# A change to a kernel

A Trainium2 kernel in Tile. Each change is traced through the code before it is run; then its result is given, and at the end why.

## The inputs

The reference program's inputs, by name, type and shape:

~~~text
x: float32 [8192, 32]
src: int32 [262144]
dst: int32 [262144]
edge_attr_32: float32 [262144, 32]
edge_attr_4: float32 [262144, 4]
edge_type_64: int32 [262144]
edge_weight: float32 [262144]
L0_gnn_weight: float32 [64, 32, 32]
L3_gnn_W1: float32 [32, 64]
L3_gnn_b1: float32 [64]
L3_gnn_W2: float32 [64, 256]
L3_gnn_b2: float32 [256]
L3_gnn_si_w0: float32 [8, 8]
L3_gnn_si_w1: float32 [8, 8]
~~~

## The kernel

This version passes the check below.

~~~python
from contextlib import ExitStack
import numpy as np
import concourse.bacc as bacc
import concourse.bass as bass
import concourse.tile as tile
from concourse import mybir
from concourse._compat import with_exitstack
from concourse.bass_utils import run_bass_kernel_spmd
from concourse.masks import make_identity
FP = mybir.dt.float32
BF = mybir.dt.bfloat16
I32 = mybir.dt.int32
AF = mybir.ActivationFunctionType
OP = mybir.AluOpType
AX = mybir.AxisListType
PSUM = bass.MemoryType.PSUM
DRAM = bass.MemoryType.DRAM
P = 128
N = 8192
E = 262144
D = 32
R = 64
NB = N // P
NC = E // P
TG = 4
GE = TG * P
NPAD = NB * GE
NSLOT = E + NPAD
NG = NSLOT // GE
SG = 8
NSG = NG // SG
ST = SG * TG
NT = NSLOT // P
W = 40
BC = 16
CH = 64
CC = 512
NCC = P * D // CC
EPS = 1e-5
ALPHA = 0.25
C110 = 1.0 / np.sqrt(3.0)
SI = 1.0 / np.sqrt(8.0)
@with_exitstack
def gnn_kernel(ctx: ExitStack, tc, x, src, dst, ea32, ea4, et, ew, w0, w1, b1, w2, si, out):
    nc = tc.nc
    V, A, G, T = nc.vector, nc.scalar, nc.gpsimd, nc.tensor
    dram = ctx.enter_context(tc.tile_pool(name="dram", bufs=1, space=DRAM))
    const = ctx.enter_context(tc.tile_pool(name="const", bufs=1))
    recs = dram.tile([NSLOT, W], FP, name="recs")
    ytab = dram.tile([N * R, D], FP, name="ytab")
    xtabs = [dram.tile([N, D], FP, name=f"xtab{i}") for i in range(3)]
    parts = [dram.tile([NG, P, D], FP, name=f"parts{i}") for i in range(4)]
    ident = const.tile([P, P], FP, name="ident")
    make_identity(nc, ident)
    iota_n = const.tile([P, P], FP, name="iota_n")
    G.iota(iota_n, pattern=[[1, P]], base=0, channel_multiplier=0, allow_small_or_imprecise_dtypes=True)
    iota_p = const.tile([P, 1], FP, name="iota_p")
    G.iota(iota_p, pattern=[[0, 1]], base=0, channel_multiplier=1, allow_small_or_imprecise_dtypes=True)
    eps = const.tile([P, 1], FP, name="eps")
    V.memset(eps, EPS)
    ones_f = const.tile([P, P], FP, name="ones_f")
    V.memset(ones_f, 1.0)
    gsel = const.tile([P, 5, NB], FP, name="gsel")
    with ExitStack() as ph:
        big = ph.enter_context(tc.tile_pool(name="big", bufs=1))
        wk = ph.enter_context(tc.tile_pool(name="wk", bufs=2))
        rp = ph.enter_context(tc.tile_pool(name="rp", bufs=3))
        ps = ph.enter_context(tc.tile_pool(name="ps", bufs=1, space=PSUM))
        dst_i = big.tile([P, NC], I32, name="dst_i")
        nc.sync.dma_start(dst_i, dst.rearrange("(p c) -> p c", p=P))
        src_i = big.tile([P, NC], I32, name="src_i")
        A.dma_start(src_i, src.rearrange("(p c) -> p c", p=P))
        et_i = big.tile([P, NC], I32, name="et_i")
        A.dma_start(et_i, et.rearrange("(p c) -> p c", p=P))
        ew_s = big.tile([P, NC], FP, name="ew_s")
        nc.sync.dma_start(ew_s, ew.rearrange("(p c) -> p c", p=P))
        bk_i = big.tile([P, NC], I32, name="bk_i")
        V.tensor_scalar(bk_i, dst_i, 7, None, op0=OP.arith_shift_right)
        bk = big.tile([P, NC], BF, name="bk")
        V.tensor_copy(bk, bk_i)
        lo_i = big.tile([P, NC], I32, name="lo_i")
        V.tensor_scalar(lo_i, dst_i, 127, None, op0=OP.bitwise_and)
        cnt = big.tile([P, NB], FP, name="cnt")
        for b in range(NB):
            eq = wk.tile([P, NC], BF, name="eq")
            V.tensor_scalar(eq, bk, float(b), None, op0=OP.is_equal, op1=OP.add, accum_out=cnt[:, b:b + 1])
        upper = big.tile([P, P], FP, name="upper")
        V.tensor_scalar(upper, iota_n, iota_p, None, op0=OP.is_gt)
        upper_b = big.tile([P, P], BF, name="upper_b")
        V.tensor_copy(upper_b, upper)
        ones_b = big.tile([P, P], BF, name="ones_b")
        V.memset(ones_b, 1.0)
        def groups_of(shape, n, name):
            i = big.tile(shape, I32, name=name + "_i")
            V.tensor_scalar(i, n, float(GE - 1), None, op0=OP.add)
            j = big.tile(shape, I32, name=name + "_j")
            V.tensor_scalar(j, i, GE.bit_length() - 1, None, op0=OP.arith_shift_right)
            f = big.tile(shape, FP, name=name)
            V.tensor_copy(f, j)
            return f
        nb_ps = ps.tile([NB, P], FP, name="pa")
        T.matmul(nb_ps, cnt, ones_f, start=True, stop=True)
        pg = groups_of([NB, P], nb_ps, "pg")
        gs_ps = ps.tile([P, NB], FP, name="pa")
        T.matmul(gs_ps, pg, upper[:NB, :NB], start=True, stop=True)
        gstart = big.tile([P, NB], FP, name="gstart")
        V.tensor_copy(gstart, gs_ps)
        ge_ps = ps.tile([P, NB], FP, name="pa")
        T.matmul(ge_ps, pg, ident[:NB, :NB], start=True, stop=True)
        gend = big.tile([P, NB], FP, name="gend")
        V.tensor_add(gend, gstart, ge_ps)
        gid = big.tile([P, 5], FP, name="gid")
        G.iota(gid, pattern=[[P, 5]], base=0, channel_multiplier=1, allow_small_or_imprecise_dtypes=True)
        for c in range(5):
            lt = big.tile([P, NB], FP, name="lt")
            V.tensor_scalar(lt, gend, gid[:, c:c + 1], None, op0=OP.is_gt)
            V.scalar_tensor_tensor(gsel[:, c, :], gstart, gid[:, c:c + 1], lt, op0=OP.is_le, op1=OP.mult)
        nn_ps = ps.tile([P, 1], FP, name="pa")
        cnt2 = big.tile([P, NB, 2], FP, name="cnt2")
        V.tensor_copy(cnt2, cnt[:, :, None].to_broadcast([P, NB, 2]))
        T.matmul(nn_ps, cnt2.rearrange("p b h -> p (b h)"), ones_f[:, :1], start=True, stop=True)
        pn = big.tile([P, 2], FP, name="pn")
        V.tensor_copy(pn[:, 1:2], nn_ps)
        pgc = groups_of([P, 1], pn[:, 1:2], "pgc")
        V.tensor_copy(pn[:, 0:1], pgc)
        half = big.tile([P, NB, 2], FP, name="half")
        G.iota(half, pattern=[[2, NB], [0, 2]], base=0, channel_multiplier=0, allow_small_or_imprecise_dtypes=True)
        par_i = big.tile([P, 1], I32, name="par_i")
        G.iota(par_i, pattern=[[0, 1]], base=0, channel_multiplier=1)
        par_j = big.tile([P, 1], I32, name="par_j")
        V.tensor_scalar(par_j, par_i, 1, None, op0=OP.bitwise_and)
        par = big.tile([P, 1], FP, name="par")
        V.tensor_copy(par, par_j)
        even = big.tile([P, 1], FP, name="even")
        V.tensor_scalar(even, par, -1.0, 1.0, op0=OP.mult, op1=OP.add)
        m2 = big.tile([P, P], FP, name="m2")
        V.tensor_scalar(m2, half.rearrange("p b h -> p (b h)"), iota_p, even, op0=OP.is_gt, op1=OP.mult)
        pre_ps = ps.tile([P, 2], FP, name="pa")
        T.matmul(pre_ps, m2, pn, start=True, stop=True)
        pre = big.tile([P, 2], FP, name="pre")
        V.tensor_copy(pre, pre_ps)
        tot_ps = ps.tile([P, 1], FP, name="pa")
        T.matmul(tot_ps, even.to_broadcast([P, P]), pn[:, 0:1], start=True, stop=True)
        sc = big.tile([P, 8], FP, name="sc")
        s_ = lambda k: sc[:, k:k + 1]
        V.tensor_scalar(s_(0), pre[:, 0:1], float(GE), pn[:, 1:2], op0=OP.mult, op1=OP.add)
        V.tensor_scalar(s_(1), pn[:, 0:1], float(GE), pn[:, 1:2], op0=OP.mult, op1=OP.subtract)
        bix = big.tile([P, 1], FP, name="bix")
        V.tensor_sub(bix, iota_p, par)
        V.tensor_scalar(s_(2), bix, float(GE // 2), pre[:, 1:2], op0=OP.mult, op1=OP.add)
        V.tensor_sub(s_(3), tot_ps, pre[:, 0:1])
        V.tensor_scalar(s_(4), s_(3), float(GE), s_(2), op0=OP.mult, op1=OP.add)
        V.tensor_sub(s_(5), s_(4), s_(1))
        V.tensor_sub(s_(6), s_(0), s_(5))
        half_ge = GE // 2
        jv = big.tile([P, half_ge], FP, name="jv")
        G.iota(jv, pattern=[[1, half_ge]], base=0, channel_multiplier=0, allow_small_or_imprecise_dtypes=True)
        V.tensor_scalar(s_(7), par, float(half_ge), None, op0=OP.mult)
        jw = big.tile([P, half_ge], FP, name="jw")
        V.tensor_scalar(jw, jv, s_(7), None, op0=OP.add)
        used = big.tile([P, half_ge], FP, name="used")
        V.tensor_scalar(used, jw, s_(1), s_(6), op0=OP.is_lt, op1=OP.mult)
        ppos = big.tile([P, half_ge], I32, name="ppos")
        V.scalar_tensor_tensor(ppos, jw, s_(5), used, op0=OP.add, op1=OP.add)
        prec = big.tile([P, W], FP, name="prec")
        V.memset(prec, 0.0)
        V.memset(prec[:, 2:3], float(P))
        def scatter(pos, rec):
            st = G.indirect_dma_start(
                out=recs[:, :], out_offset=bass.IndirectOffsetOnAxis(ap=pos, axis=0), in_=rec, in_offset=None)
            tc.declare_no_dep(st.ins, group="recs", reason="each edge has a row of its own")
            tc.add_to_no_dep_group("recs", st.ins)
        iota_b = big.tile([P, NB, BC], BF, name="iota_b")
        G.iota(iota_b, pattern=[[1, NB], [0, BC]], base=0, channel_multiplier=0, allow_small_or_imprecise_dtypes=True)
        before = big.tile([P, BC, BC], BF, name="before")
        V.tensor_tensor(before, iota_n[:, :BC, None].to_broadcast([P, BC, BC]),
                        iota_n[:, None, :BC].to_broadcast([P, BC, BC]), op=OP.is_gt)
        w0_s = big.tile([D, R * D], FP, name="w0_s")
        nc.sync.dma_start(w0_s, w0)
        x_t = big.tile([P, NB, D], FP, name="x_t")
        A.dma_start(x_t, x.rearrange("(j p) d -> p j d", p=P))
        def table(j):
            tp = ps.tile([D, P], FP, name="pt")
            T.transpose(tp, x_t[:, j, :], ident)
            xT = wk.tile([D, P], FP, name="xT")
            A.activation(xT, tp, AF.Copy)
            yp = ps.tile([P, R * D], FP, name="py")
            for k in range(4):
                T.matmul(yp[:, k * 512:(k + 1) * 512], xT, w0_s[:, k * 512:(k + 1) * 512], start=True, stop=True)
            ys = wk.tile([P, R * D], FP, name="ys")
            A.activation(ys, yp, AF.Copy)
            nc.sync.dma_start(ytab[j * P * R:(j + 1) * P * R, :].rearrange("(p r) d -> p (r d)", p=P), ys)
        run = wk.tile([P, NB], FP, name="run")
        V.tensor_scalar(run, gstart, float(GE), None, op0=OP.mult)
        ea32_v = ea32.rearrange("(p c) d -> p c d", p=P)
        ea4_v = ea4.rearrange("(p c) d -> p c d", p=P)
        for ch in range(NC // CH):
            cs = slice(ch * CH, (ch + 1) * CH)
            e32 = rp.tile([P, CH, D], FP, name="e32", bufs=2)
            nc.sync.dma_start(e32, ea32_v[:, cs, :])
            e4 = rp.tile([P, CH, 4], FP, name="e4", bufs=2)
            A.dma_start(e4, ea4_v[:, cs, :])
            rec = rp.tile([P, CH, W], FP, name="rec")
            A.activation(rec[:, :, 8:], e32, AF.Copy)
            A.activation(rec[:, :, 4:8], e4, AF.Copy)
            A.activation(rec[:, :, 3], ew_s[:, cs], AF.Copy)
            A.activation(rec[:, :, 2], lo_i[:, cs], AF.Copy)
            V.tensor_copy(rec[:, :, 0], src_i[:, cs])
            V.scalar_tensor_tensor(rec[:, :, 1], src_i[:, cs], float(R), et_i[:, cs], op0=OP.mult, op1=OP.add)
            nk = CH // BC
            bkc = bk[:, cs].rearrange("p (k c) -> p k c", c=BC)
            pw = wk.tile([P, nk, BC, BC], BF, name="pw")
            for k in range(nk):
                V.tensor_tensor(pw[:, k], bkc[:, k, :, None].to_broadcast([P, BC, BC]),
                                bkc[:, k, None, :].to_broadcast([P, BC, BC]), op=OP.is_equal)
            V.tensor_tensor(pw.rearrange("p k a b -> p k (a b)"), pw.rearrange("p k a b -> p k (a b)"),
                            before.rearrange("p a b -> p (a b)")[:, None, :].to_broadcast([P, nk, BC * BC]), op=OP.mult)
            pos = wk.tile([P, nk, BC], FP, name="pos")
            V.tensor_reduce(pos, pw, AX.X, OP.add)
            sel = wk.tile([P, nk, BC], FP, name="sel")
            for k in range(nk):
                oh = wk.tile([P, NB, BC], BF, name="oh")
                V.tensor_tensor(oh, iota_b, bkc[:, k, None, :].to_broadcast([P, NB, BC]), op=OP.is_equal)
                s = wk.tile([P, NB], BF, name="s")
                with nc.allow_low_precision(reason="whole numbers up to 16"):
                    V.tensor_reduce(s, oh, AX.X, OP.add)
                pp = ps.tile([P, 2, NB], FP, name="pp", bufs=2)
                T.matmul(pp[:, 0], upper_b, s, start=True, stop=True)
                T.matmul(pp[:, 1], ones_b, s, start=True, stop=True)
                base = wk.tile([P, NB], FP, name="base")
                V.tensor_add(base, run, pp[:, 0])
                nrun = wk.tile([P, NB], FP, name="run")
                V.tensor_add(nrun, run, pp[:, 1])
                run = nrun
                pr = wk.tile([P, NB, BC], FP, name="pr")
                V.tensor_tensor(pr, oh, base[:, :, None].to_broadcast([P, NB, BC]), op=OP.mult)
                V.tensor_reduce(sel[:, k], pr.rearrange("p b c -> p c b"), AX.X, OP.add)
            posi = wk.tile([P, CH], I32, name="posi", bufs=3)
            V.tensor_add(posi, pos.rearrange("p k c -> p (k c)"), sel.rearrange("p k c -> p (k c)"))
            for c in range(CH):
                scatter(posi[:, c:c + 1], rec[:, c, :])
            for k in range(2):
                table(2 * ch + k)
        for k in range(half_ge):
            scatter(ppos[:, k:k + 1], prec)
    keep = ctx.enter_context(tc.tile_pool(name="keep", bufs=1))
    meta = keep.tile([P, NT, 4], FP, name="meta")
    xa = keep.tile([NB, P * D], FP, name="xa")
    xb = keep.tile([NB, P * D], FP, name="xb")
    nc.sync.dma_start(xa, x.rearrange("(b n) d -> b (n d)", b=NB))
    recs_v = recs.rearrange("(g p t) w -> p g (t w)", p=P, t=TG)
    def gather(dest, table, idx):
        G.indirect_dma_start(out=dest, out_offset=None, in_=table,
                             in_offset=bass.IndirectOffsetOnAxis(ap=idx, axis=0))
    def layer(l, table, x_in, x_out):
        with ExitStack() as ph:
            sb = ph.enter_context(tc.tile_pool(name=f"sb{l}", bufs=2))
            pst = ph.enter_context(tc.tile_pool(name=f"ps{l}", bufs=1, space=PSUM))
            if l == 3:
                w1_s = sb.tile([P, TG, 64], FP, name="w1_s", bufs=1)
                V.memset(w1_s, 0.0)
                for t in range(TG):
                    nc.sync.dma_start(w1_s[t * D:(t + 1) * D, t, :], w1)
                b1_s = sb.tile([64, 1], FP, name="b1_s", bufs=1)
                nc.sync.dma_start(b1_s, b1)
                w2_s = sb.tile([65, 256], FP, name="w2_s", bufs=1)
                nc.sync.dma_start(w2_s, w2)
                hts = []
                for k in range(3):
                    h = sb.tile([65, TG, P], FP, name=f"h{k}", bufs=1)
                    V.memset(h[64:65], 1.0)
                    hts.append(h)
            for g in range(NSG):
                ts = slice(g * ST, (g + 1) * ST)
                gs = slice(g * SG, (g + 1) * SG)
                if l in (0, 3):
                    rc = sb.tile([P, ST, W], FP, name="rc", bufs=3)
                    nc.sync.dma_start(rc.rearrange("p (g t) w -> p g (t w)", g=SG), recs_v[:, gs, :])
                if l == 0:
                    V.tensor_copy(meta[:, ts, :], rc[:, :, 0:4])
                idx = sb.tile([P, ST], I32, name="idx", bufs=3)
                V.tensor_copy(idx, meta[:, ts, 1 if l == 0 else 0])
                xg = sb.tile([P, ST, D], FP, name="xg", bufs=3)
                for t in range(ST):
                    gather(xg[:, t, :], table[:, :], idx[:, t:t + 1])
                if l == 1:
                    msg = sb.tile([P, ST, D], FP, name="msg")
                    V.tensor_tensor(msg, xg, meta[:, ts, 3:4].to_broadcast([P, ST, D]), op=OP.mult)
                elif l == 3:
                    msg = edge_products(sb, pst, g, rc, xg, w1_s, b1_s, w2_s, hts)
                else:
                    msg = xg
                agg = pst.tile([P, SG, D], FP, name="agg", bufs=2)
                for q in range(SG):
                    oh = sb.tile([P, TG, P], FP, name="oh", bufs=4)
                    t0 = g * ST + q * TG
                    V.tensor_tensor(oh, iota_n[:, None, :].to_broadcast([P, TG, P]),
                                    meta[:, t0:t0 + TG, 2:3].to_broadcast([P, TG, P]), op=OP.is_equal)
                    for t in range(TG):
                        T.matmul(agg[:, q, :], oh[:, t, :], msg[:, q * TG + t, :], start=(t == 0), stop=(t == TG - 1))
                ag = sb.tile([P, SG, D], FP, name="ag")
                A.activation(ag, agg, AF.Copy)
                A.dma_start(parts[l][gs].rearrange("g n d -> n g d"), ag)
        with ExitStack() as ph:
            sb = ph.enter_context(tc.tile_pool(name=f"ln{l}", bufs=2))
            pst = ph.enter_context(tc.tile_pool(name=f"lnps{l}", bufs=2, space=PSUM))
            pv = parts[l].rearrange("g n d -> g (n d)")
            if l == 3:
                si_s = sb.tile([P, P], FP, name="si_s", bufs=1)
                V.memset(si_s, 0.0)
                for q in range(4):
                    nc.sync.dma_start(si_s[q * D:(q + 1) * D, q * D:(q + 1) * D], si)
                sis = sb.tile([P, P], FP, name="sis", bufs=1)
                V.tensor_scalar(sis, si_s, float(SI), None, op0=OP.mult)
            for c in range(NCC):
                cs = slice(c * CC, (c + 1) * CC)
                nn = CC // D
                pt = sb.tile([P, 5, CC], FP, name="pt")
                nc.sync.dma_start(pt[:, 0:4, :], pv[0:4 * P, cs].rearrange("(a p) f -> p a f", p=P))
                A.dma_start(pt[0:NG - 4 * P, 4, :], pv[4 * P:, cs])
                acc = pst.tile([NB, CC], FP, name="acc")
                for a in range(5):
                    k = P if a < 4 else NG - 4 * P
                    T.matmul(acc, gsel[:k, a, :], pt[:k, a, :], start=(a == 0), stop=(a == 4))
                y = sb.tile([NB, nn, D], FP, name="y")
                yf = y.rearrange("b n d -> b (n d)")
                V.tensor_add(yf, acc, x_in[:, cs])
                if l == 3:
                    xt_p = pst.tile([P, 4, NB], FP, name="xt_p")
                    for q in range(4):
                        T.transpose(xt_p[:, q, :], x_in[:, c * CC + q * P:c * CC + (q + 1) * P], ident[:NB, :NB])
                    xt = sb.tile([P, 4, NB], FP, name="xt")
                    A.activation(xt, xt_p, AF.Copy)
                    sip = pst.tile([NB, CC], FP, name="sip")
                    for q in range(4):
                        T.matmul(sip[:, q * P:(q + 1) * P], xt[:, q, :], sis, start=True, stop=True)
                    V.tensor_add(yf, yf, sip)
                st = sb.tile([NB, 4, nn], FP, name="st")
                V.tensor_reduce(st[:, 0], y, AX.X, OP.add)
                V.tensor_scalar(st[:, 1], st[:, 0], 1.0 / D, None, op0=OP.mult)
                yc = sb.tile([NB, nn, D], FP, name="yc")
                V.tensor_sub(yc, y, st[:, 1, :, None].to_broadcast([NB, nn, D]))
                sq = sb.tile([NB, nn, D], FP, name="sq")
                A.activation(sq, yc, AF.Square)
                V.tensor_reduce(st[:, 2], sq, AX.X, OP.add)
                sd = sb.tile([NB, nn], FP, name="sd")
                A.activation(sd, st[:, 2], AF.Sqrt, bias=eps[:NB], scale=1.0 / D)
                V.reciprocal(st[:, 3], sd)
                xo = x_out[:, cs].rearrange("b (n d) -> b n d", d=D)
                V.tensor_tensor(xo, yc, st[:, 3, :, None].to_broadcast([NB, nn, D]), op=OP.mult)
                where = out if l == 3 else xtabs[l]
                A.dma_start(where.rearrange("(b n) d -> b (n d)", b=NB)[:, cs], x_out[:, cs])
    def edge_products(sb, pst, g, rc, xg, w1_s, b1_s, w2_s, hts):
        sh = sb.tile([P, ST, 4], FP, name="sh")
        V.tensor_scalar(sh, rc[:, :, 4:8], ALPHA, None, op0=OP.mult)
        shc = sb.tile([P, ST, 3], FP, name="shc")
        V.tensor_scalar(shc, rc[:, :, 5:8], float(ALPHA * C110), None, op0=OP.mult)
        v = xg[:, :, 8:].rearrange("p t (i m) -> p t i m", m=3)
        a0 = sb.tile([P, ST, 16], FP, name="a0")
        V.tensor_tensor(a0[:, :, 0:8], xg[:, :, 0:8], sh[:, :, 0:1].to_broadcast([P, ST, 8]), op=OP.mult)
        vs = sb.tile([P, ST, 8, 3], FP, name="vs")
        V.tensor_tensor(vs, v, shc[:, :, None, :].to_broadcast([P, ST, 8, 3]), op=OP.mult)
        V.tensor_reduce(a0[:, :, 8:16], vs, AX.X, OP.add)
        vm = sb.tile([P, ST, 3, 8], FP, name="vm")
        V.tensor_tensor(vm.rearrange("p t m i -> p t (m i)").rearrange("p t (m i) -> p t i m", i=8), v,
                        sh[:, :, None, 0:1].to_broadcast([P, ST, 8, 3]), op=OP.mult)
        msg = sb.tile([P, ST, D], FP, name="msg")
        red = sb.tile([P, ST, 4, 8], FP, name="red")
        ea = sb.tile([P, ST * D], FP, name="ea")
        A.activation(ea.rearrange("p (t f) -> p t f", f=D), rc[:, :, 8:], AF.Copy)
        for q in range(SG):
            qs = slice(q * TG, (q + 1) * TG)
            ef_p = pst.tile([P, P], FP, name="ef_p")
            T.transpose(ef_p, ea[:, q * P:(q + 1) * P], ident)
            ef = sb.tile([P, P], FP, name="ef")
            A.activation(ef, ef_p, AF.Copy)
            h_p = pst.tile([64, TG, P], FP, name="h_p")
            for t in range(TG):
                T.matmul(h_p[:, t, :], w1_s[:, t, :], ef, start=True, stop=True)
            h = hts[(g * SG + q) % len(hts)]
            A.activation(h[0:64], h_p, AF.Relu, bias=b1_s)
            w_p = pst.tile([P, TG, 256], FP, name="w_p", bufs=2)
            for t in range(TG):
                T.matmul(w_p[:, t, :], h[:, t, :], w2_s, start=True, stop=True)
            p0 = sb.tile([P, TG, 8, 16], FP, name="p0")
            V.tensor_tensor(p0, w_p[:, :, 0:128].rearrange("p t (o k) -> p t o k", k=16),
                            a0[:, qs, None, :].to_broadcast([P, TG, 8, 16]), op=OP.mult)
            V.tensor_reduce(msg[:, qs, 0:8], p0, AX.X, OP.add)
            p1 = sb.tile([P, TG, 4, 64], FP, name="p1")
            V.tensor_tensor(p1[:, :, 0].rearrange("p t (o i) -> p t o i", i=8),
                            w_p[:, :, 128:192].rearrange("p t (o i) -> p t o i", i=8),
                            xg[:, qs, None, 0:8].to_broadcast([P, TG, 8, 8]), op=OP.mult)
            for m in range(3):
                V.tensor_tensor(p1[:, :, 1 + m].rearrange("p t (o i) -> p t o i", i=8),
                                w_p[:, :, 192:256].rearrange("p t (o i) -> p t o i", i=8),
                                vm[:, qs, m, None, :].to_broadcast([P, TG, 8, 8]), op=OP.mult)
            V.tensor_reduce(red[:, qs], p1.rearrange("p t k (o i) -> p t (k o) i", i=8), AX.X, OP.add)
        tm = sb.tile([P, ST, 8, 3], FP, name="tm")
        V.tensor_tensor(tm, red[:, :, 0, :, None].to_broadcast([P, ST, 8, 3]),
                        sh[:, :, None, 1:4].to_broadcast([P, ST, 8, 3]), op=OP.mult)
        V.tensor_tensor(msg[:, :, 8:].rearrange("p t (o m) -> p t o m", m=3), tm,
                        red[:, :, 1:4, :].rearrange("p t m o -> p t o m"), op=OP.add)
        return msg
    layer(0, ytab, xa, xb)
    layer(1, xtabs[0], xb, xa)
    layer(2, xtabs[1], xa, xb)
    layer(3, xtabs[2], xb, xa)
def kernel(**inputs):
    g = {k: np.asarray(v) for k, v in inputs.items()}
    w0 = g["L0_gnn_weight"].transpose(1, 0, 2).reshape(D, R * D)
    w2 = np.concatenate([g["L3_gnn_W2"], g["L3_gnn_b2"][None]]).reshape(65, 4, 8, 8)
    w2 = np.concatenate([
        w2[:, [0, 3]].transpose(0, 3, 1, 2).reshape(65, 128),
        w2[:, 1].transpose(0, 2, 1).reshape(65, 64),
        w2[:, 2].transpose(0, 2, 1).reshape(65, 64)], axis=1)
    si = np.zeros((D, D), g["L3_gnn_si_w0"].dtype)
    si[:8, :8] = g["L3_gnn_si_w0"]
    for m in range(3):
        si[8 + m::3, 8 + m::3] = g["L3_gnn_si_w1"]
    arrays = {
        "x": g["x"], "src": g["src"], "dst": g["dst"], "ea32": g["edge_attr_32"], "ea4": g["edge_attr_4"],
        "et": g["edge_type_64"], "ew": g["edge_weight"], "w0": w0, "w1": g["L3_gnn_W1"],
        "b1": g["L3_gnn_b1"].reshape(64, 1), "w2": w2, "si": si,
    }
    arrays = {f"in_{k}": np.ascontiguousarray(v) for k, v in arrays.items()}
    nc = bacc.Bacc("TRN2", target_bir_lowering=False, num_devices=1)
    args = [nc.dram_tensor(k, v.shape, mybir.dt.from_np(v.dtype), kind="ExternalInput").ap()
            for k, v in arrays.items()]
    out = nc.dram_tensor("out_x", (N, D), FP, kind="ExternalOutput").ap()
    with tile.TileContext(nc) as tc:
        gnn_kernel(tc, *args, out)
    r = run_bass_kernel_spmd(nc, [arrays], core_ids=[0])
    return r.results[0]["out_x"]
~~~

## The check

Each version is built for the chip and then run in the instruction-level simulator with its race detector on. The run must end, and the outputs must be finite and agree with the reference within bounds. A version can fail by a data race, a semaphore race, a deadlock, NaN or inf, wrong values, a read of memory that it has not written, or a refusal by the build. The simulator fills memory that was never written with NaN and refuses most reads of bytes that still belong to an earlier tile. Tile gives a tile its slot at its first write; tiles of one tag take their slots in the order in which the code first writes them, while other ready work may be reordered; a deadlock over slots is found when the kernel is built. The race detector takes semaphore waits and drains, with what follows from them, as order. Queue order serves between TensorE's matmuls and transposes, except in the row-tile case below; on another engine it does not order a compute instruction's write after an earlier compute instruction's read, whatever the distance. It also counts as data races, when nothing orders them, two engines on one PSUM bank and 32-partition quadrant, reads included; two matmuls from different row tiles of one tiling mode into one bank and quadrant; and two Pool instructions in which different Q7 cores both read or both write the same 16 partitions, the cores being counted from each operand's start partition. A wait on an engine's compute instruction covers its earlier compute instructions. Most reads of SBUF or PSUM bytes last written under another tensor's name are refused, padding included.

## Change 1, to the kernel above

~~~diff
--- before.py
+++ after.py
@@ -21,6 +21,16 @@
 D = 32
 R = 64
 NB = N // P
+EPS = 1e-5
+ALPHA = 0.25
+C110 = 1.0 / np.sqrt(3.0)
+SI = 1.0 / np.sqrt(8.0)
+TT = E // P
+GT = 8
+GG = TT // GT
+WS = N // GG
+WT = 32
+LC = 8
 NC = E // P
 TG = 4
 GE = TG * P
@@ -36,12 +46,487 @@
 CH = 64
 CC = 512
 NCC = P * D // CC
-EPS = 1e-5
-ALPHA = 0.25
-C110 = 1.0 / np.sqrt(3.0)
-SI = 1.0 / np.sqrt(8.0)
+class Flow:
+    def __init__(self, tc, engine, name):
+        self.e, self.n, self.seen = engine, 0, {}
+        self.sem = tc.alloc_semaphore(f"{name}_done")
+    def after(self, *marks):
+        for sem, n in filter(None, marks):
+            if self.seen.get(id(sem), 0) < n:
+                self.e.wait_ge(sem, n)
+                self.seen[id(sem)] = n
+        return self.e
+    def mark(self, ins):
+        ins.then_inc(self.sem, 1)
+        self.n += 1
+        self.seen_self = self.n
+        return (self.sem, self.n)
+class Landing:
+    def __init__(self, tc, name):
+        self.sem, self.n = tc.alloc_semaphore(name), 0
+    def add(self, ins):
+        ins.then_inc(self.sem, 16)
+        self.n += 16
+        return (self.sem, self.n)
+    def mark(self):
+        return (self.sem, self.n)
 @with_exitstack
-def gnn_kernel(ctx: ExitStack, tc, x, src, dst, ea32, ea4, et, ew, w0, w1, b1, w2, si, out):
+def in_order(ctx: ExitStack, tc, x, a, w0, w1, b1, w2, si, keep):
+    nc = tc.nc
+    dram = ctx.enter_context(tc.tile_pool(name="fdram", bufs=1, space=DRAM))
+    const = ctx.enter_context(tc.tile_pool(name="fconst", bufs=1))
+    pool = ctx.enter_context(tc.tile_pool(name="fps", bufs=1, space=PSUM))
+    m = {}
+    m["ytab"] = dram.tile([N * R, D], FP, name="fytab")
+    m["xtabs"] = [dram.tile([N, D], FP, name=f"fxtab{i}") for i in range(3)]
+    def sb(name, shape, dt=FP):
+        m[name] = const.tile(shape, dt, name="f_" + name)
+    for name in ("x_a", "x_b"):
+        sb(name, [P, NB, D])
+    for name, dt in (("src", I32), ("row", I32), ("rel", FP), ("ew", FP)):
+        sb(name, [P, TT], dt)
+    sb("ident", [P, P])
+    sb("shift", [P, 10 * WS])
+    sb("iota_s", [P, P])
+    sb("eps", [P, 1])
+    sb("ones", [P, 1])
+    sb("ok", [P, 4])
+    sb("win", [P, GG, D])
+    sb("xg", [P, 4, WT, D])
+    sb("lnf", [P, 3, LC * D])
+    sb("lns", [P, 4, LC])
+    sb("arena", [P, 24 * 1024 - 512])
+    m["bank"] = pool.tile([P, 8, 512], FP, name="bank")
+    res = keep.tile([P, NB, D], FP, name="res")
+    bad = keep.tile([1, 1], I32, name="bad")
+    with tc.tile_critical():
+        raw_layers(tc, x, a, w0, w1, b1, w2, si, m, res, bad)
+    return res, bad
+def raw_layers(tc, x, a, w0, w1, b1, w2, si, m, res, bad):
+    nc = tc.nc
+    PE, V, A, G, S = (Flow(tc, e, n) for e, n in ((nc.tensor, "pe"), (nc.vector, "dve"), (nc.scalar, "act"),
+                                                  (nc.gpsimd, "pool"), (nc.sync, "sp")))
+    bank, arena = m["bank"], m["arena"]
+    x_a, x_b, src, row, rel, ew = (m[k] for k in ("x_a", "x_b", "src", "row", "rel", "ew"))
+    ident, shift, eps, ok, win, xg = (m[k] for k in ("ident", "shift", "eps", "ok", "win", "xg"))
+    ytab, xtabs = m["ytab"], m["xtabs"]
+    class Carve:
+        def __init__(self):
+            self.at = 0
+        def __call__(self, *shape, parts=P):
+            n = int(np.prod(shape))
+            v = arena[:parts, self.at:self.at + n]
+            self.at += n
+            assert self.at <= arena.shape[1], self.at
+            if len(shape) == 2:
+                v = v.rearrange("p (a b) -> p a b", b=shape[1])
+            elif len(shape) == 3:
+                v = v.rearrange("p (a b c) -> p a b c", b=shape[1], c=shape[2])
+            elif len(shape) == 4:
+                v = v.rearrange("p (a b c d) -> p a b c d", b=shape[1], c=shape[2], d=shape[3])
+            return v
+    def load(q, sem, dest, source):
+        return Landing(tc, sem).add(q.e.dma_start(dest, source))
+    x_in = load(S, "ld_x", x_a, x.rearrange("(d p) f -> p d f", p=P))
+    cut = Carve()
+    w0_s = cut(R * D)
+    xT = cut(NB // 4, P)
+    ys = cut(2, 4, R * D)
+    tmp = [m["xg"].rearrange("p k t f -> p (k t f)")[:, k * TT:(k + 1) * TT].bitcast(I32) for k in range(2)]
+    base = m["win"].rearrange("p g f -> p (g f)")[:, 0:TT].rearrange("p (g t) -> p g t", t=GT)
+    w_ld = Landing(tc, "ld_w0")
+    for q in range(4):
+        w_in = w_ld.add(A.e.dma_start(w0_s[q * D:(q + 1) * D, :], w0))
+    et_in = load(S, "ld_et", tmp[0], a["et"])
+    src_in = load(A, "ld_src", src, a["src"])
+    dst_in = load(S, "ld_dst", tmp[1], a["dst"])
+    ew_in = load(A, "ld_ew", ew, a["ew"])
+    iota = bank[:, 7, 0:P]
+    ids = m["shift"][:, 96:96 + P]
+    z0 = V.mark(V.e.memset(shift, 0.0))
+    g0 = G.mark(G.e.iota(m["iota_s"], pattern=[[1, P]], base=0, channel_multiplier=0,
+                         allow_small_or_imprecise_dtypes=True))
+    G.mark(G.e.memset(ident, 0.0))
+    G.after((G.sem, G.n))
+    g1 = G.mark(G.e.affine_select(out=ident, in_=ident, compare_op=OP.not_equal, fill=1.0, base=0,
+                                  pattern=[[-1, P]], channel_multiplier=1))
+    g2 = G.mark(G.e.iota(base, pattern=[[WS, GG], [0, GT]], base=-WS, channel_multiplier=0,
+                         allow_small_or_imprecise_dtypes=True))
+    V.e.memset(eps, EPS)
+    V.e.memset(m["ones"], 1.0)
+    V.after(g0)
+    V.e.tensor_copy(iota, m["iota_s"])
+    V.after(g1, z0)
+    v_id = V.mark(V.e.tensor_copy(ids, ident))
+    PE.after(x_in, g1)
+    half = {}
+    for j in range(NB // 4):
+        b = 6 + j % 2 if j % 2 == 0 else 5
+        PE.after(half.get(b))
+        tm = PE.mark(PE.e.transpose(bank[:, b, 0:P], x_a[:, 4 * j:4 * j + 4, :].rearrange("p d f -> p (d f)"), ident))
+        V.after(tm)
+        half[b] = V.mark(V.e.tensor_copy(xT[:, j, :], bank[:, b, 0:P]))
+    xt_done = half[5]
+    y_ld = [[Landing(tc, f"st_y{k}{q}") for q in range(4)] for k in range(2)]
+    PE.after(w_in, half[6], half[5])
+    freed = [None] * 3
+    n = 0
+    for j in range(NB // 4):
+        for k in range(2):
+            for q in range(4):
+                yp = bank[:, 2 * (n % 3):2 * (n % 3) + 2, :]
+                PE.after(freed[n % 3])
+                for h in range(2):
+                    c = (2 * k + h) * 512
+                    ins = PE.e.matmul(yp[:, h], xT[q * D:(q + 1) * D, j, :], w0_s[q * D:(q + 1) * D, c:c + 512],
+                                      start=True, stop=True)
+                pm = PE.mark(ins)
+                o = ys[:, j % 2, q, k * 1024:(k + 1) * 1024]
+                yf = yp.rearrange("p h c -> p (h c)")
+                ld = y_ld[j % 2][q]
+                if q % 2:
+                    V.after(pm, ld.mark() if j > 1 else None)
+                    done = V.mark(V.e.tensor_copy(o, yf))
+                else:
+                    A.after(pm, ld.mark() if j > 1 else None)
+                    done = A.mark(A.e.activation(o, yf, AF.Copy))
+                freed[n % 3] = done
+                n += 1
+                if k == 1:
+                    d = 4 * j + q
+                    Q = S if q % 2 else A
+                    Q.after(done)
+                    ld.add(Q.e.dma_start(ytab[d * P * R:(d + 1) * P * R, :].rearrange("(p r) f -> p (r f)", p=P),
+                                         ys[:, j % 2, q, :]))
+    y_done = [ld.mark() for lds in y_ld for ld in lds]
+    V.after(src_in, et_in, dst_in, g2)
+    r0 = V.mark(V.e.scalar_tensor_tensor(row, src, float(R), tmp[0], op0=OP.mult, op1=OP.add))
+    V.after(V.mark(V.e.tensor_copy(rel, tmp[1])))
+    V.after(V.mark(V.e.tensor_sub(rel, rel, base.rearrange("p g t -> p (g t)"))))
+    V.e.tensor_reduce(ok[:, 0:1], rel, AX.X, OP.max)
+    V.after(V.mark(V.e.tensor_reduce(ok[:, 1:2], rel, AX.X, OP.min)))
+    V.after(V.mark(V.e.tensor_scalar(ok[:, 2:3], ok[:, 0:1], float(P - 1), None, op0=OP.is_gt)))
+    om = V.mark(V.e.tensor_scalar(ok[:, 3:4], ok[:, 1:2], 0.0, ok[:, 2:3], op0=OP.is_lt, op1=OP.max))
+    PE.after(om, *freed)
+    pm = PE.mark(PE.e.matmul(bank[0:1, 0, 0:1], ok[:, 3:4], m["ones"], start=True, stop=True))
+    V.after(pm)
+    setup = V.mark(V.e.tensor_copy(bad, bank[0:1, 0, 0:1]))
+    A.after(setup)
+    g_ld = [Landing(tc, f"gath{k}") for k in range(4)]
+    state = {"n": 0}
+    taken = [None] * 4
+    def gathers(table, idx, s):
+        k = state["n"] % 4
+        state["n"] += 1
+        G.after(taken[k])
+        for t in range(WT):
+            G.e.indirect_dma_start(out=xg[:, k, t, :], out_offset=None, in_=table[:, :],
+                                   in_offset=bass.IndirectOffsetOnAxis(ap=idx[:, s * WT + t:s * WT + t + 1], axis=0)
+                                   ).then_inc(g_ld[k].sem, 16)
+        g_ld[k].n += 16 * WT
+        return k, g_ld[k].mark()
+    lnf, lns = m["lnf"], m["lns"]
+    x_st = [Landing(tc, f"st_x{l}") for l in range(3)]
+    ln_last = [None]
+    def normalize(l, c, acc, acc_free, wins, x_in, x_out):
+        d0 = c * LC
+        todo = []
+        for j in [0, 1, 2, 3, -2, -1, 4]:
+            lo, hi = 0, LC
+            while 4 * (d0 + lo) + j < 0:
+                lo += 1
+            while 4 * (d0 + hi - 1) + j >= GG:
+                hi -= 1
+            if lo < hi:
+                todo.append((j, lo, hi))
+        wv = win.rearrange("p (d j) f -> p d j f", j=4)
+        PE.after(acc_free, wins)
+        for n, (j, lo, hi) in enumerate(todo):
+            g0 = 4 * (d0 + lo) + j
+            ins = PE.e.matmul(acc[:, lo * D:hi * D].rearrange("p (d f) -> p d f", f=D),
+                              shift[:, P - WS * j:2 * P - WS * j], wv[:, g0 // 4:g0 // 4 + hi - lo, g0 % 4, :],
+                              start=(n == 0), stop=(n == len(todo) - 1))
+        pm = PE.mark(ins)
+        ds = slice(d0, d0 + LC)
+        y, yc, sq = (lnf[:, k].rearrange("p (d f) -> p d f", f=D) for k in range(3))
+        V.after(pm, ln_last[0])
+        read = V.mark(V.e.tensor_add(y, acc.rearrange("p (d f) -> p d f", f=D), x_in[:, ds, :]))
+        V.after(read)
+        V.after(V.mark(V.e.tensor_reduce(lns[:, 0], y, AX.X, OP.add)))
+        V.after(V.mark(V.e.tensor_scalar(lns[:, 1], lns[:, 0], 1.0 / D, None, op0=OP.mult)))
+        vm = V.mark(V.e.tensor_sub(yc, y, lns[:, 1, :, None].to_broadcast([P, LC, D])))
+        A.after(vm)
+        am = A.mark(A.e.activation(sq, yc, AF.Square))
+        V.after(am)
+        vm = V.mark(V.e.tensor_reduce(lns[:, 2], sq, AX.X, OP.add))
+        A.after(vm)
+        am = A.mark(A.e.activation(lns[:, 0], lns[:, 2], AF.Sqrt, bias=eps, scale=1.0 / D))
+        V.after(am)
+        V.after(V.mark(V.e.reciprocal(lns[:, 3], lns[:, 0])))
+        ln_last[0] = V.mark(V.e.tensor_tensor(x_out[:, ds, :], yc, lns[:, 3, :, None].to_broadcast([P, LC, D]),
+                                              op=OP.mult))
+        if l < 3:
+            S.after(ln_last[0])
+            x_st[l].add(S.e.dma_start(xtabs[l].rearrange("(d p) f -> p d f", p=P)[:, ds, :], x_out[:, ds, :]))
+        return read
+    def ready(c):
+        return min(GG, 4 * (LC * (c + 1) - 1) + 5)
+    NS = TT // WT
+    cut = Carve()
+    oh = cut(2, WT, P)
+    msg = cut(2, WT, D)
+    oh_free = [None, None]
+    agg_free = [setup, setup]
+    acc_free = [setup, setup]
+    last_acc = 0
+    def one_hot(o, t, n):
+        return V.e.tensor_tensor(o, iota[:, None, :].to_broadcast([P, n, P]),
+                                 rel[:, t:t + n, None].to_broadcast([P, n, P]), op=OP.is_equal)
+    for l, (table, x_in, x_out) in enumerate(((ytab, x_a, x_b), (xtabs[0], x_b, x_a), (xtabs[1], x_a, x_b))):
+        if l == 0:
+            G.after(r0, *y_done)
+            V.after(*y_done)
+        else:
+            G.after(x_st[l - 1].mark())
+        if l == 1:
+            V.after(ew_in)
+        done = 0
+        per = 512 // D
+        for s in range(NS):
+            k, landed = gathers(table, row if l == 0 else src, s)
+            o = s % 2
+            V.after(oh_free[o])
+            for t in range(0, WT, 16):
+                om = one_hot(oh[:, o, t:t + 16], s * WT + t, 16)
+            om = V.mark(om)
+            mv = xg[:, k]
+            if l == 1:
+                V.after(landed)
+                mv = msg[:, o]
+                taken[k] = om = V.mark(V.e.tensor_tensor(
+                    mv, xg[:, k], ew[:, s * WT:(s + 1) * WT, None].to_broadcast([P, WT, D]), op=OP.mult))
+            else:
+                PE.after(landed)
+            PE.after(om)
+            for t in range(WT):
+                g = (s * WT + t) // GT
+                bk = (g // per) % 2
+                if t % GT == 0 and g % per == 0:
+                    PE.after(agg_free[bk])
+                c = g % per
+                ins = PE.e.matmul(bank[:, bk, c * D:(c + 1) * D], oh[:, o, t, :], mv[:, t, :],
+                                  start=(t % GT == 0), stop=(t % GT == GT - 1))
+            oh_free[o] = pm = PE.mark(ins)
+            if l != 1:
+                taken[k] = pm
+            g += 1
+            if g % per == 0:
+                A.after(pm)
+                agg_free[bk] = am = A.mark(A.e.activation(win[:, g - per:g, :].rearrange("p g f -> p (g f)"),
+                                                          bank[:, bk, :], AF.Copy))
+                while done < NB // LC and ready(done) <= g:
+                    ac = 2 + last_acc % 2
+                    last_acc += 1
+                    acc_free[ac - 2] = normalize(l, done, bank[:, ac, 0:LC * D], acc_free[ac - 2], am, x_in, x_out)
+                    done += 1
+    cut = Carve()
+    free = [oh_free[0], oh_free[1], ln_last[0]]
+    w1_s = cut(64)
+    b1_s = cut(1)
+    w2_s = cut(256)
+    hs = cut(3, 512)
+    si_s, sis = cut(P), cut(P)
+    z = cut(NB, D)
+    zx = cut(2, P)
+    ef = cut(3, 2, 512)
+    sh = cut(3, WT, 4)
+    a0 = cut(2, WT, 16)
+    vs = cut(WT, 8, 3)
+    a1 = cut(WT, 8)
+    vm = cut(2, WT, 3, 8)
+    MW = 344
+    NP, NO = 5, 5
+    p = cut(NP, 4, MW)
+    pr = cut(2, 4, 64)
+    red = cut(2, 4, 8)
+    oh = cut(NO, 4, P)
+    r1 = cut(24)
+    S.after(*free)
+    V.after(*free)
+    c_ld = Landing(tc, "ld_c")
+    for q in range(4):
+        c_ld.add(S.e.dma_start(w1_s[q * D:(q + 1) * D, :], w1))
+    c_ld.add(S.e.dma_start(b1_s[0:64], b1))
+    c_ld.add(S.e.dma_start(w2_s[0:65], w2))
+    zm = V.mark(V.e.memset(si_s, 0.0))
+    for k in range(3):
+        hm = V.mark(V.e.memset(hs[64:65, k], 1.0))
+    S.after(zm)
+    for q in range(4):
+        c_in = c_ld.add(S.e.dma_start(si_s[q * D:(q + 1) * D, q * D:(q + 1) * D], si))
+    e_ld = [Landing(tc, f"ld_ef{k}") for k in range(3)]
+    s_ld = [Landing(tc, f"ld_sh{k}") for k in range(3)]
+    ef_free, sh_free = [None] * 3, [None] * 3
+    NQ = TT // 4
+    G.after(x_st[2].mark())
+    batch = {}
+    def fetch(s):
+        k = s % 3
+        S.after(ef_free[k], sh_free[k])
+        e_in = e_ld[k].add(S.e.dma_start(ef[:, k], a["ea32"][:, 2 * s:2 * s + 2, :]))
+        s_in = s_ld[k].add(S.e.dma_start(sh[:, k].rearrange("p t c -> p (t c)"),
+                                         a["ea4"][:, 4 * s * WT:4 * (s + 1) * WT]))
+        batch[s] = dict(e=e_in, s=s_in)
+    def factors(s):
+        k, landed = gathers(xtabs[2], src, s)
+        b = batch[s]
+        b["xg"] = k
+        shv = sh[:, s % 3]
+        u = s % 2
+        V.after(b["s"])
+        sm = V.mark(V.e.tensor_scalar(shv, shv, ALPHA, None, op0=OP.mult))
+        V.after(landed, sm)
+        xv = xg[:, k]
+        v = xv[:, :, 8:].rearrange("p t (i m) -> p t i m", m=3)
+        vmk = V.mark(V.e.tensor_tensor(vs, v, shv[:, :, None, 1:4].to_broadcast([P, WT, 8, 3]), op=OP.mult))
+        V.e.tensor_tensor(a0[:, u, :, 0:8], xv[:, :, 0:8], shv[:, :, 0:1].to_broadcast([P, WT, 8]), op=OP.mult)
+        V.e.tensor_tensor(vm[:, u].rearrange("p t m i -> p t i m"), v,
+                          shv[:, :, None, 0:1].to_broadcast([P, WT, 8, 3]), op=OP.mult)
+        V.after(vmk)
+        rm = V.mark(V.e.tensor_reduce(a1, vs, AX.X, OP.add))
+        V.after(rm)
+        b["f"] = V.mark(V.e.tensor_scalar(a0[:, u, :, 8:16], a1, float(C110), None, op0=OP.mult))
+    V.after(c_in)
+    V.after(V.mark(V.e.tensor_scalar(sis, si_s, float(SI), None, op0=OP.mult)))
+    fetch(0)
+    fetch(1)
+    fetch(2)
+    PE.after(*free, *agg_free)
+    A.after(*free)
+    sv = (V.sem, V.n)
+    zf = [None, None]
+    for j in range(NB // 4):
+        xv = x_b[:, 4 * j:4 * j + 4, :].rearrange("p d f -> p (d f)")
+        u = j % 2
+        PE.after(zf[u])
+        tm = PE.mark(PE.e.transpose(bank[:, 3 + u, 0:P], xv, ident))
+        A.after(tm)
+        am = A.mark(A.e.activation(zx[:, u], bank[:, 3 + u, 0:P], AF.Copy))
+        PE.after(am, sv)
+        pm = PE.mark(PE.e.matmul(bank[:, 5 + u, 0:P], zx[:, u], sis, start=True, stop=True))
+        V.after(pm)
+        zf[u] = zm = V.mark(V.e.tensor_add(z[:, 4 * j:4 * j + 4, :].rearrange("p d f -> p (d f)"),
+                                           bank[:, 5 + u, 0:P], xv))
+    PE.after(*zf)
+    A.after(c_in, hm)
+    h_free = zm
+    w_free = [zm, zm]
+    agg_free = [zm, zm]
+    quad = {}
+    w_mark = {}
+    nxt = [0]
+    done = 0
+    def w_bank():
+        k = nxt[0] % 2
+        nxt[0] += 1
+        return k, bank[:, 3 + 2 * k:5 + 2 * k, :].rearrange("p b (h c) -> p (b h) c", c=256)
+    def hidden(q):
+        s, r = q // 8, q % 4
+        k = s % 3
+        PE.after(batch[s]["e"], quad.get(q - 1, {}).get("h", h_free))
+        pm = PE.mark(PE.e.matmul(bank[0:64, 2, :], w1_s[r * D:(r + 1) * D, :],
+                                 ef[r * D:(r + 1) * D, k, (q % 8) // 4, :], start=True, stop=True))
+        if q % 8 == 7:
+            ef_free[k] = pm
+        A.after(pm, quad.get(q - 3, {}).get("w"))
+        quad[q] = dict(h=A.mark(A.e.activation(hs[0:64, q % 3], bank[0:64, 2, :], AF.Relu, bias=b1_s[0:64])))
+    factors(0)
+    PE.after(c_in)
+    hidden(0)
+    for q in range(NQ + 4):
+        if q + 1 < NQ:
+            hidden(q + 1)
+        if q < NQ:
+            k, wp = w_bank()
+            PE.after(quad[q]["h"], w_free[k])
+            for t in range(4):
+                ins = PE.e.matmul(wp[:, t, :], hs[0:65, q % 3, t * P:(t + 1) * P], w2_s[0:65], start=True, stop=True)
+            quad[q]["w"] = PE.mark(ins)
+            quad[q]["k"] = k, wp
+        c = q - 3
+        if 0 <= c < NQ:
+            g = c // 2
+            PE.after(quad[c + 2]["v"], agg_free[g % 2] if c % 2 == 0 else None)
+            for t in range(4):
+                ins = PE.e.matmul(bank[:, g % 2, 0:MW], oh[:, c % NO, t, :], p[:, c % NP, t, :],
+                                  start=(c % 2 == 0 and t == 0), stop=(c % 2 == 1 and t == 3))
+            quad[c]["a"] = PE.mark(ins)
+        prev = (V.sem, V.n)
+        if q % 8 == 6 and q // 8 + 1 < NS:
+            s = q // 8 + 1
+            factors(s)
+            if s + 2 < NS:
+                fetch(s + 2)
+        V.after(prev)
+        if q < NQ:
+            V.after(batch[q // 8]["f"])
+        V.after(quad.get(q - NP, {}).get("a"))
+        ins = None
+        if 0 <= q - 2 < NQ:
+            c = q - 2
+            ins = V.e.tensor_tensor(p[:, c % NP, :, 320:344].rearrange("p t (o m) -> p t o m", m=3),
+                                    red[:, c % 2, :, :, None].to_broadcast([P, 4, 8, 3]),
+                                    sh[:, (c // 8) % 3, (c % 8) * 4:(c % 8) * 4 + 4, None, 1:4].to_broadcast([P, 4, 8, 3]),
+                                    op=OP.mult)
+            if c % 8 == 7:
+                sh_last = c // 8
+        if 0 <= q - 1 < NQ:
+            ins = V.e.tensor_reduce(red[:, (q - 1) % 2], pr[:, (q - 1) % 2].rearrange("p t (o i) -> p t o i", i=8),
+                                    AX.X, OP.add)
+        if q < NQ:
+            k, wp = quad[q]["k"]
+            s, u = q // 8, (q // 8) % 2
+            qs = slice((q % 8) * 4, (q % 8) * 4 + 4)
+            pq = p[:, q % NP]
+            V.after(quad[q]["w"])
+            V.e.tensor_tensor(pr[:, q % 2].rearrange("p t (o i) -> p t o i", i=8),
+                              wp[:, :, 128:192].rearrange("p t (o i) -> p t o i", i=8),
+                              xg[:, batch[s]["xg"], qs, None, 0:8].to_broadcast([P, 4, 8, 8]), op=OP.mult)
+            V.e.tensor_tensor(pq[:, :, 0:128].rearrange("p t (o k) -> p t o k", k=16),
+                              wp[:, :, 0:128].rearrange("p t (o k) -> p t o k", k=16),
+                              a0[:, u, qs, None, :].to_broadcast([P, 4, 8, 16]), op=OP.mult)
+            for mm in range(3):
+                V.e.tensor_tensor(pq[:, :, 128 + 64 * mm:192 + 64 * mm].rearrange("p t (o i) -> p t o i", i=8),
+                                  wp[:, :, 192:256].rearrange("p t (o i) -> p t o i", i=8),
+                                  vm[:, u, qs, mm, None, :].to_broadcast([P, 4, 8, 8]), op=OP.mult)
+            ins = one_hot(oh[:, q % NO], 4 * q, 4)
+        if ins is not None:
+            d = V.mark(ins)
+            if q < NQ + 2:
+                quad.setdefault(q, {})["v"] = d
+            if q < NQ:
+                w_free[k] = d
+                if q % 8 == 7:
+                    taken[batch[s]["xg"]] = d
+            if 0 <= q - 2 < NQ and (q - 2) % 8 == 7:
+                sh_free[((q - 2) // 8) % 3] = d
+        c = q - 3
+        if 0 <= c < NQ and c % 2 == 1:
+            g = c // 2
+            V.after(quad[c]["a"])
+            V.e.tensor_reduce(win[:, g, 0:8], bank[:, g % 2, 0:128].rearrange("p (o k) -> p o k", k=16), AX.X, OP.add)
+            rm = V.mark(V.e.tensor_reduce(r1, bank[:, g % 2, 128:320].rearrange("p (mo i) -> p mo i", i=8), AX.X, OP.add))
+            V.after(rm)
+            gm = V.mark(V.e.tensor_tensor(win[:, g, 8:].rearrange("p (o m) -> p o m", m=3),
+                                          bank[:, g % 2, 320:344].rearrange("p (o m) -> p o m", m=3),
+                                          r1.rearrange("p (m o) -> p o m", o=8), op=OP.add))
+            agg_free[g % 2] = gm
+            while done < NB // LC and ready(done) <= g + 1:
+                k, wp = w_bank()
+                w_free[k] = normalize(3, done, bank[:, 3 + 2 * k, 0:LC * D], w_free[k], gm, z, res)
+                done += 1
+@with_exitstack
+def any_order(ctx: ExitStack, tc, x, src, dst, ea32, ea4, et, ew, w0, w1, b1, w2, si, out):
     nc = tc.nc
     V, A, G, T = nc.vector, nc.scalar, nc.gpsimd, nc.tensor
     dram = ctx.enter_context(tc.tile_pool(name="dram", bufs=1, space=DRAM))
@@ -405,6 +890,16 @@
     layer(1, xtabs[0], xb, xa)
     layer(2, xtabs[1], xa, xb)
     layer(3, xtabs[2], xb, xa)
+@with_exitstack
+def gnn_kernel(ctx: ExitStack, tc, x, src, dst, ea32, ea4, et, ew, w0, w1, b1, w2, si, laid, out):
+    nc = tc.nc
+    keep = ctx.enter_context(tc.tile_pool(name="result", bufs=1))
+    res, bad = in_order(tc, x, laid, w0, w1, b1, w2, si, keep)
+    n_bad = nc.values_load(bad[0:1, 0:1], min_val=0, max_val=P)
+    with tc.If(n_bad == 0) as fits:
+        nc.sync.dma_start(out.rearrange("(d p) f -> p d f", p=P), res)
+    with fits.Else():
+        any_order(tc, x, src, dst, ea32, ea4, et, ew, w0, w1, b1, w2, si, out)
 def kernel(**inputs):
     g = {k: np.asarray(v) for k, v in inputs.items()}
     w0 = g["L0_gnn_weight"].transpose(1, 0, 2).reshape(D, R * D)
@@ -422,12 +917,18 @@
         "et": g["edge_type_64"], "ew": g["edge_weight"], "w0": w0, "w1": g["L3_gnn_W1"],
         "b1": g["L3_gnn_b1"].reshape(64, 1), "w2": w2, "si": si,
     }
+    laid = {k: arrays[k].reshape(TT, P).T for k in ("src", "dst", "et", "ew")}
+    laid["ea4"] = arrays["ea4"].reshape(TT, P, 4).transpose(1, 0, 2).reshape(P, TT * 4)
+    laid["ea32"] = arrays["ea32"].reshape(P, 4, 512, D).transpose(1, 3, 0, 2).reshape(P, P, 512)
     arrays = {f"in_{k}": np.ascontiguousarray(v) for k, v in arrays.items()}
+    laid = {f"laid_{k}": np.ascontiguousarray(v) for k, v in laid.items()}
     nc = bacc.Bacc("TRN2", target_bir_lowering=False, num_devices=1)
     args = [nc.dram_tensor(k, v.shape, mybir.dt.from_np(v.dtype), kind="ExternalInput").ap()
             for k, v in arrays.items()]
+    more = {k[5:]: nc.dram_tensor(k, v.shape, mybir.dt.from_np(v.dtype), kind="ExternalInput").ap()
+            for k, v in laid.items()}
     out = nc.dram_tensor("out_x", (N, D), FP, kind="ExternalOutput").ap()
     with tile.TileContext(nc) as tc:
-        gnn_kernel(tc, *args, out)
-    r = run_bass_kernel_spmd(nc, [arrays], core_ids=[0])
+        gnn_kernel(tc, *args, more, out)
+    r = run_bass_kernel_spmd(nc, [arrays | laid], core_ids=[0])
     return r.results[0]["out_x"]
~~~

### Trace

1. The diff, in order.
   - Constants: EPS, ALPHA, C110 and SI move up. New: TT=2048, GT=8, GG=256, WS=32, WT=32, LC=8.
   - `Flow` and `Landing`: hand semaphores, +1 per marked instruction and +16 per DMA.
   - `in_order`: pools fdram, fconst and fps (8 PSUM banks), `res`, `bad`, and one `tile_critical`.
   - `raw_layers` setup: loads, iota in bank 7, `ids`, transposes in banks 5 and 6, ytab through banks 0-5, `row`, `rel`, `ok`, `bad`.
   - Layers 0-2: gathers into four xg slots, banks 0-1 aggregate, banks 2-3 normalize.
   - Layer 3: recarved arena, three ef/sh slots, banks 0-6.
   - The old kernel becomes `any_order`, under `Else`. The host adds transposed arrays.

2. SBUF space in bytes: x_a and x_b 16384; src, row, rel, ew 32768; ident and iota_s 1024; shift 1280; win 32768; xg 16384; lnf 3072; lns 128; arena 24064·4 = 96256; res 8192. The sum is 208256, plus a few small tiles. The SBUF page of the Trainium skill gives about 208 KiB usable, 212992, so roughly 4.7 KB remain. PSUM is 8·2 KiB, exactly full.

3. Arena carving. Setup: 2048+2048+16384 = 20480. Layers 0-2: 8192+2048 = 10240. Layer 3: running the cuts through hs gives 1857, through sis 2113, z 4161, zx 4417, ef 7489, sh 7873, a0 8897, vs 9665, a1 9921, vm 11457, p 18337, pr 18849, red 18913, oh 21473, r1 21497. All are below 24064, so the assert holds.

4. Is the shift algebra right? `ids` is columns 96..223, so `shift[:, P - WS*j:2*P - WS*j]` puts window row k at m = k+32j−32. `base=-WS` makes the window's node 32g−32+k, with g=4d+j. They agree. j=4 reads columns 0..127 and j=−2 reads 192..319 of 320. The first matmul, j=0, covers all 8 blocks with start=True. For c=0, j=−2, lo becomes 1, g0=2, and seven blocks are read. `ready(0)`=33 matches the last window, 32. This closes.

5. PSUM in setup. Transposes alternate banks 6 and 5, each waiting on `half`. The yp pairs are banks 0-1, 2-3 and 4-5, and `PE.after(w_in, half[6], half[5])` releases bank 5. A pair returns to PE only through `freed`. A different row tile entering the same bank therefore waits on an evacuation. Bank 7 keeps iota and no later slice names it; `w_bank` reaches banks 3-6.

6. xg in setup: `tmp` views it as int32. `tmp[0]` is floats 0..2047 (slots 0 and 1) and `tmp[1]` is floats 2048..4095 (slots 2 and 3). `tmp[0]` is last read by `r0 = V.mark(V.e.scalar_tensor_tensor(row, src, float(R), tmp[0], ...))`. `tmp[1]` is read by the next Vector instruction, `V.e.tensor_copy(rel, tmp[1])`. Layer 0 begins with `G.after(r0, *y_done)`.
   Question: does anything make the gather for s=2 wait for the copy? In `gathers`, `G.after(taken[k])` sees None for k=0..3 on the first round, so no new wait is emitted. The y_done stores depend on ytab copies that precede r0. The copy's own mark is consumed only by `V.after`, on Vector. Hence the Pool queue can issue writes to xg[:,2] and xg[:,3] knowing only that r0 is done. The read of `tmp[1]` is unordered against those writes: a write after read across engines with no wait between.

7. Does a later wait cover it? The `om`/`setup` marks go to PE and ACT, not to Pool. For s=4, `taken[0]` is a PE mark, which comes after slots 2 and 3 were already written. The race in step 6 stays, on a pair that is close in time on Vector but separated on Pool by 64 gathers.

8. win across layers. ACT writes win after `A.after(pm)`, and that PE mark is later than the previous layer's normalize matmuls on PE, so the old reads are covered. In layer 3 Vector writes win after `quad[c]["a"]`, likewise a later PE mark. `base` in win was read by Vector before `setup`, and ACT waits on `setup`. These close.

9. Gather semaphores: each slot's 32 DMAs add 512, and the consumer waits for the full total. The next round waits for `taken[k]`, a mark made after the consumer's own wait. No partial total is waited on, so the shared-semaphore warning of the Trainium skill's DMA page is met. x_st, w_ld and c_ld are also awaited at their totals.

10. Layer 3's sh slots. `fetch(s)` uses slot s%3 and waits `S.after(ef_free[k], sh_free[k])`. Before the loop, batches 0, 1 and 2 fill slots 0, 1 and 2. At q=6, `q % 8 == 6` gives s=1, so `fetch(3)` goes to slot 0.
    - `ef_free[0]` was set at the top of that trip, by `hidden(7)`.
    - `sh_free[0]` is set only where `(q - 2) % 8 == 7`, that is at q=9. At q=6 it is still None.
    - The reads of slot 0 through `sh[:, (c // 8) % 3, ...]` with c=q−2 occur at q=2 to 9; those at q=6 (c=4), 7, 8 and 9 are emitted after the fetch.
    
    The DMA of batch 3's ea4 into slot 0 is therefore ordered only after a PE mark for ef. Nothing orders it with the Vector reads for c=4..7.

11. A middle trip, q=14: `fetch(4)`, slot 1, `sh_free[1]` unset until q=17; the same. At q=30, `fetch(6)`, slot 0: `sh_free[0]` holds the mark of batch 0, while batch 3 occupies the slot until q=33. The last fetch, batch 63 at q=486, repeats it. Each time the stale mark is three batches old. Overwritten factors would also lack ALPHA, so finite wrong numbers may accompany the race.

12. Remaining layer 3 buffers. `pr` and `red` alternate by parity, and `V.after(prev)` covers the previous trip. `p` and `oh` with five slots wait for `quad[q-5]["a"]`. hs waits for the w mark three quads back. Banks 3-6 rotate through `w_free`. These close.

13. Weighing. Space, shapes and initial writes hold as printed, and no cycle of waits appears. Step 6's unordered write into live xg bytes is met first, and step 10's missing sh wait recurs 61 times later. Neither depends on a rare schedule, since the edges are simply not emitted. The forecast is that the race detector reports a data race between a DMA write and a Vector read in SBUF.

Verdict before the run: it fails with a data race (chance of passing: 4 in 100).

### Result

The version failed with a data race.

~~~text
RaceCondition: Single-core race (core 0)
WRITE(f_xg_83) without proper synchronization with prior op READ(f_xg_83) which is DVE instruction #87, but this WRITE is only synchronized with DVE instructions through #86. The current op is SDMA packets on SWDGE queue 0 (qPoolDynamic) engines 0,1,2,3,4,5,6,7,8,9,10,11,12,13,14,15 (#64 on engine 0).
Prior Instruction I-1009 : DVE TensorCopy out=[dt.float32@f_rel_74_set:[[2048, 128], [1, 2048]]] in=[dt.int32@f_xg_83_set+2048:[[4096, 128], [1, 2048]]]  update:S[dve_done]++1
Current Instruction I-1308 :  PL DMACopy out=[dt.float32@f_xg_83_set+2048:[[4096, 128], [1, 32]]] in=[dt.float32@fytab_66_set:[[32, 524288], [1, 32]], dt.int32@f_row_73_set+64:[[2048, 128], [1, 1]], R[Pool_last_index_1306]] queue=qPoolDynamic mode=Copy oob_is_err=True cce_op=AluOpType.bypass single_packet=False ant_dge_precooked=False  update:S[gath2]+=16
~~~

## Trying a fix

Step 6 found it: DVE #87 (I-1009) is the rel copy from `f_xg_83+2048`, while I-1308 on `gath2` knows only r0, #86. Pool must wait for `setup`. Step 10's premature sh fetch is the same slip; fetching after `sh_free` is set cures it.

~~~diff
--- before.py
+++ after.py
@@ -285,5 +285,5 @@
     for l, (table, x_in, x_out) in enumerate(((ytab, x_a, x_b), (xtabs[0], x_b, x_a), (xtabs[1], x_a, x_b))):
         if l == 0:
-            G.after(r0, *y_done)
+            G.after(setup, *y_done)
             V.after(*y_done)
         else:
@@ -466,6 +466,4 @@
             s = q // 8 + 1
             factors(s)
-            if s + 2 < NS:
-                fetch(s + 2)
         V.after(prev)
         if q < NQ:
@@ -511,4 +509,6 @@
             if 0 <= q - 2 < NQ and (q - 2) % 8 == 7:
                 sh_free[((q - 2) // 8) % 3] = d
+                if (q - 2) // 8 + 3 < NS:
+                    fetch((q - 2) // 8 + 3)
         c = q - 3
         if 0 <= c < NQ and c % 2 == 1:
~~~

`setup` is a later Vector mark than the copy, so it covers both views of xg. Batch 3 is now fetched at q=9, after the last sh read of batch 0, and first used at q=22; batches 3 to 63 are each fetched once. No cycle of waits appears and no space is added. A fault hidden in the long hand-synchronised part remains the main risk. Chance of passing: 77 in 100.

The patched version passed the check.

The run confirms that the two repairs, printed as three hunks, pass together; neither repair was tested alone, and the patched version was not run on a chip. It cures the reported race by a real wait. `setup` is later than the copy needs, so Pool also waits for the `ok` and `bad` work. Fetching batch 3 at q=9 instead of q=6 gives up three trips of prefetch lead. Nothing else of the change is lost.

## Why change 1 failed

A buffer may be refilled only after its last reader, and a wait on an engine's compute instruction covers its earlier compute instructions, not its later ones. Before the change the gathers wrote tiles that Tile tracked; inside `tile_critical` the waits are written by hand.

The overview page of the Trainium skill calls unsynchronized concurrent access a real hazard. On a chip, a late copy would turn gathered floats into `rel`; with 64 gathers issued first, the copy likely wins in practice (not run).

The trace in hindsight. The forecast of failure was right, and step 6 decided it.

One claim is false. Step 11 says "Each time the stale mark is three batches old"; for batches 3, 4 and 5, fetched at q=6, 14 and 22, `sh_free` is still None, and only from batch 6 does an old mark exist.

Step 10's missing wait is visible in the code, but the first run stopped earlier, so no message confirms it. The patched version does not have it: each later fetch follows the `sh_free` mark of the batch that held its slot. Its passing run bears out, for the simulator, the space, carving and bank findings of steps 2, 3 and 5.

To carry over. When a hand-synchronized kernel borrows a buffer for setup data, list the last reader of every borrowed part and check that the engine starting the first refill waits, directly or through a chain of waits, on a mark at or after that reader, since first-round "free" marks can be None, as `taken` is here.
